# A change to a kernel

A Trainium2 kernel in raw Bass. Each change is traced through the code before it is run; then its result is given, and at the end why.

## The inputs

From the reference program:

~~~python
kernel_name = 'mk_sandwich_d1_jaxref_r8_e04fa8'
_drawn_inputs = setup_inputs
def setup_inputs(seed: int=0):
    np.random.seed(seed)
    _w = jnp.asarray
    def _L0_attn_setup():
        import jax, jax.numpy as jnp
        import numpy as np
        DIM = 256
        HIDDEN = 256
        HEADS = 4
        HD = HIDDEN // HEADS
        EPS = 1e-06
        BATCH = 4
        SEQ = 256
        key = jax.random.key(seed)
        k0, k1, k2, k3 = jax.random.split(key, 4)
        s = 0.02
        x = jax.random.normal(k0, (BATCH, SEQ, DIM), dtype=jnp.float32)
        W_in = jax.random.normal(k1, (HIDDEN, DIM), dtype=jnp.float32) * s
        W_gate = jax.random.normal(k2, (4 * HIDDEN, HIDDEN), dtype=jnp.float32) * s
        b_gate = jnp.zeros((4 * HIDDEN,), dtype=jnp.float32)
        rms_w = jnp.ones((HD,), dtype=jnp.float32)
        W_out = jax.random.normal(k3, (DIM, HIDDEN), dtype=jnp.float32) * s
        return {'x': x, 'W_in': W_in, 'W_gate': W_gate, 'b_gate': b_gate, 'rms_w': rms_w, 'W_out': W_out}
    _L0_attn_in = _L0_attn_setup()
    def _L0_ffn_setup():
        import jax, jax.numpy as jnp
        import numpy as np
        ALPHA = 1.702
        LIMIT = 7.0
        TOP_K = 4
        B, S, H = (1, 128, 256)
        E, D = (16, 256)
        key = jax.random.key(seed)
        ks = jax.random.split(key, 7)
        s = 0.02
        return {'hidden_states': jax.random.normal(ks[0], (B, S, H), dtype=jnp.float32), 'router_weight': jax.random.normal(ks[1], (E, H), dtype=jnp.float32) * s, 'router_bias': jax.random.normal(ks[2], (E,), dtype=jnp.float32) * s, 'gate_up_proj': jax.random.normal(ks[3], (E, H, 2 * D), dtype=jnp.float32) * s, 'gate_up_proj_bias': jax.random.normal(ks[4], (E, 2 * D), dtype=jnp.float32) * s, 'down_proj': jax.random.normal(ks[5], (E, D, H), dtype=jnp.float32) * s, 'down_proj_bias': jax.random.normal(ks[6], (E, H), dtype=jnp.float32) * s}
    _L0_ffn_in = _L0_ffn_setup()
    _d = {'L0_attn_x': _L0_attn_in['x'], 'L0_attn_W_in': _L0_attn_in['W_in'], 'L0_attn_W_gate': _L0_attn_in['W_gate'], 'L0_attn_b_gate': _L0_attn_in['b_gate'], 'L0_attn_rms_w': _L0_attn_in['rms_w'], 'L0_attn_W_out': _L0_attn_in['W_out'], 'L0_ffn_router_weight': _L0_ffn_in['router_weight'], 'L0_ffn_router_bias': _L0_ffn_in['router_bias'], 'L0_ffn_gate_up_proj': _L0_ffn_in['gate_up_proj'], 'L0_ffn_gate_up_proj_bias': _L0_ffn_in['gate_up_proj_bias'], 'L0_ffn_down_proj': _L0_ffn_in['down_proj'], 'L0_ffn_down_proj_bias': _L0_ffn_in['down_proj_bias']}
    _x0 = _d['L0_attn_x']
    _d['L0_attn_x'] = jax.random.normal(jax.random.fold_in(jax.random.key(seed), 1), (16, 256, 256), dtype=_x0.dtype)
    del _x0
    return _d
def setup_inputs(seed=0):
    import zlib
    import numpy as np
    out = dict(_drawn_inputs(seed))
    spreads = {'L0_attn_b_gate': (0.0, 0.1), 'L0_attn_rms_w': (1.0, 0.2)}
    factors = {}
    for name, (base, spread) in spreads.items():
        noise = np.random.default_rng([zlib.crc32(name.encode()), seed]).standard_normal(out[name].shape)
        drawn = base * np.exp(spread * noise) if base else spread * noise
        out[name] = jnp.asarray(drawn.astype(out[name].dtype))
    for name, factor in factors.items():
        out[name] = (out[name] * factor).astype(out[name].dtype)
    return out
~~~

## The kernel

This version passes the check below. Parts that the changes do not touch are left out, as marked.

~~~python
import concourse.bass as bass
from concourse import mybir
from contextlib import ExitStack
import math
import numpy as np
P = 128
BATCH, SEQ, DIM = 16, 256, 256
TOKENS = BATCH * SEQ
HEADS, HD = 4, 64
PAIRS = 2
KT = DIM // P
BLK = 512
BT = BLK // P
NBLK = TOKENS // BLK
NTILE = TOKENS // P
GATES = 4 * DIM
CHUNKS = GATES // P
E, TOPK, FF = 16, 4, 256
ROW = DIM + 2 * E
REGION = TOKENS + P
PAD0 = E * REGION
ZROWS = TOKENS * TOPK
TILES = (ZROWS + E * (P - 1)) // P
UN = 8
YU = 12
ARENA = 15136
MU = 16
NB = 3
NX = 3
A_LAG, D_LAG = 3, 4
HELD = 12
EARLY = 48
PADS_AT = 16
EARLY_AT = 4
COUNT_AT = 1
LATE = TILES - EARLY
SPARE = TILES - ZROWS // P
LIMIT, ALPHA = 7.0, 1.702
GLU_TOP = LIMIT * (1.0 + math.tanh(LIMIT * ALPHA / 2))
EXP_LOW = 40
LN_EPS, RMS_EPS = 1e-5, 1e-6
MAGIC = float(0x5F1FFFF9)
ROOT_A, ROOT_B = 0.375 * 0.703952253, 0.375 * 0.703952253 * 2.38924456
SUMS = 2
PART = 1024
PARTS_GU, PARTS_DN = E * KT * 2 * FF // PART, E * KT * DIM // PART
PARTS = PARTS_GU + PARTS_DN
GU0 = PARTS_DN + 1
SLOTS = PARTS + 2
XRING = 5
CONV_DN = ((1, 4), (1, 6), (2, 2), (2, 4), (2, 6), (3, 2), (3, 4), (3, 6))
CONV_GU = ((4, 4), (4, 6), (5, 2), (5, 4), (5, 6), (6, 2), (6, 4), (6, 6), (7, 2), (7, 4), (7, 6),
           (8, 0), (8, 2), (8, 4), (8, 5), (8, 6))
SQUARE_AT = (((0, 4),) * 2 + ((0, 5),) * 2 + ((0, 6),) * 2 + ((0, 7),) * 2
             + ((1, 2), (1, 3), (1, 3), (1, 5), (1, 5), (1, 7), (1, 7))
             + ((2, 0),) + ((2, 4),) * 3 + ((2, 5),) + ((3, 0),) + ((3, 4),) * 3)
X_BITS, A_BITS = 11, 9
C_IDENT, C_HALF, C_IOTA, C_BASE, C_DEST, C_SEL = 0, 128, 130, 146, 162, 178
C_PAD = C_SEL + 8 * P
C_SPARE = C_PAD + 2 * E
C_LEN = C_SPARE + 2 * SPARE
DUMP0 = TOKENS
B_TRI, B_ONE = 0, 128
B_LEN = 256
# ... lines 65 to 83 left out
class Link:
    def __init__(self, eng, sem):
        self.eng, self.sem, self.n = eng, sem, 0
    def __call__(self, ins, apart=False):
        ins.then_inc(self.sem, 1)
        self.n += 1
        self.eng.wait_ge(self.sem, self.n)
        if apart:
            self.eng.nop(nofuse=True)
    def send(self, ins):
        ins.then_inc(self.sem, 1)
        self.n += 1
        return self.n
    def wait(self, count):
        self.eng.wait_ge(self.sem, count)
def build(nc, x, w_in, w_gate, b_gate, rms_w, w_out, w_router, b_router, w_gu, b_gu, w_dn, b_dn,
# ... lines 100 to 102 left out
    ALU = mybir.AluOpType
    ACT = mybir.ActivationFunctionType
    AX = mybir.AxisListType.X
    ds = bass.ds
    ctx = ExitStack()
    with ctx:
        def sb(name, shape, dt=f32):
            return ctx.enter_context(nc.sbuf_tensor(name, shape, dt))
        def sem(name):
            return ctx.enter_context(nc.semaphore(name))
        routed = nc.dram_tensor("routed", [PAD0 + SPARE * P, ROW], f32, kind="Internal").ap()
        neg_mem = nc.dram_tensor("neg_mem", [E, 2 * FF], f32, kind="Internal").ap()
        bias_mem = nc.dram_tensor("bias_mem", [E, 2 * FF], f32, kind="Internal").ap()
        routed16 = routed.bitcast(f16)
        pairs = routed.rearrange("r (c two) -> (r c) two", two=2)
        sums = [nc.dram_tensor(f"sums{a}", [TOKENS + (E + SPARE) * P, DIM], f32, kind="Internal").ap() for a in range(SUMS)]
        X = sb("X", [P, XRING * BT, DIM])
        W = sb("W", [P, SLOTS * PART])
        K = sb("K", [P, C_LEN])
        KB = sb("KB", [P, B_LEN], bf16)
# ... lines 123 to 132 left out
        PS = ctx.enter_context(nc.psum_tensor("PS", [P, 8, 512], f32))
# ... lines 134 to 139 left out
        def cut(n, parts=P):
            lo = at[0]
            at[0] += n
            assert at[0] <= ARENA
            return arena[0:parts, lo:lo + n]
# ... lines 145 to 155 left out
        x2T = yn_flat.rearrange("p (k t) -> p k t", k=KT)
        WoT = cut(PAIRS * DIM).rearrange("p (k g) -> p k g", k=PAIRS)
        WrT = cut(KT * E).rearrange("p (k g) -> p k g", k=KT)
# ... lines 159 to 183 left out
        def tiny(n, dt=f32, parts=P):
            lo = sat[0]
            sat[0] += n
            assert sat[0] <= 1024
            v = small[0:parts, lo:lo + n]
            return v if dt == f32 else v.bitcast(dt)
# ... lines 190 to 198 left out
        mr1 = tiny(NTILE)
        rs = tiny(BT + BT * HEADS + BT)
        r2, mr2, mr3 = tiny(BT), tiny(BT), tiny(BT)
        rT = tiny(P, parts=BT * HEADS)
        top = tiny(BT * 8).rearrange("p (j s) -> p j s", s=8)
        topi = tiny(BT * 8, u32).rearrange("p (j s) -> p j s", s=8)
        logit = PS[:, 7, 0:BT * E].rearrange("p (j s) -> p j s", s=E)
        wexp = tiny(BT * E).rearrange("p (j s) -> p j s", s=E)
        wsum = tiny(BT)
        dest = K[:, C_DEST:C_DEST + BT]
        st4 = tiny(2 * BT * 6).rearrange("p (j s) -> p j s", s=6)
        mv4 = tiny(2 * BT * 2).rearrange("p (j s) -> p j s", s=2)
        r4, mr4 = [[tiny(2 * BT) for _ in range(2)] for _ in range(2)]
# ... lines 212 to 228 left out
        before = sb("before", [P, E], bf16)
# ... lines 230 to 250 left out
        r1_ready, r3_ready = sem("r1_ready"), sem("r3_ready")
        x2_ready, x2T_mm, x2T_ready = sem("x2_ready"), sem("x2T_mm"), sem("x2T_ready")
        log_mm, wdiff, wexp_ready = sem("log_mm"), sem("wdiff"), sem("wexp_ready")
        chosen_ready, rank_mm, before_ready = sem("chosen_ready"), sem("rank_mm"), sem("before_ready")
        slot_ready = sem("slot_ready")
        rows_sent = [sem(f"rows_sent{b}") for b in range(2)]
        rows_free = sem("rows_free")
        v_link = sem("v_link")
        cnt_mm, cols_ready = sem("cnt_mm"), sem("cols_ready")
        tab_mm, tab_ready, pad_sent = sem("tab_mm"), sem("tab_ready"), sem("pad_sent")
        x_in = [sem(f"x_in{u}") for u in range(UN)]
        x_mm, xq_ready, ident16_ready = sem("x_mm"), sem("xq_ready"), sem("ident16_ready")
        meta_in = [sem(f"meta_in{u}") for u in range(MU)]
# ... lines 264 to 275 left out
        out_v = out.rearrange("(n p) d -> p n d", p=P)
        def steps(step):
            for s in range(NBLK + 2):
                step(s)
        def block_x(b):
            return X[:, BT * (b % XRING):BT * (b % XRING + 1), :]
        def order(n):
            return PARTS_GU + n if n < PARTS_DN else n - PARTS_DN
        def place(c):
            return c - PARTS_GU if c >= PARTS_GU else GU0 + c
        def held(table, top, eng, first, n):
            _, values = nc.values_load_multi_w_load_instructions(
                table[0:1, ds(first, n)], engines=[eng], min_val=0, max_val=top,
                skip_runtime_bounds_check_because="the table holds counts, capped at the last spare tile")
            return values
        def part(j):
            return (0, j, EARLY - j) if j < EARLY else (1, j - EARLY, TILES - j)
        def acc_bank(j):
            return j % 2 if j < EARLY else (j - EARLY + 2) % 3
        def tiles(step, eng=None, name=None):
            known = []
            for j in range(TILES + D_LAG):
# ... lines 298 to 306 left out
        def source(c):
            return W[:, (place(c) + 1) * PART:(place(c) + 2) * PART]
        def halves(c):
            both = W16[:, place(c) * 2 * PART:(place(c) + 1) * 2 * PART].rearrange(
                "p (e h x) -> p h e x", e=2 if c >= PARTS_GU else 1, h=2)
            return both[:, 0, :, :], both[:, 1, :, :]
        def on(s0, lag):
            return 0 <= s0 - lag < NBLK
        @block.sync
        def _(sp):
            sp.sem_inc(rows_free, 2)
            sp.sem_inc(squared, 1)
            sp.sem_inc(y2_ready, 2)
            def load_x(b):
                sp.dma_start(block_x(b), x_v[:, BT * b:BT * (b + 1), :]).then_inc(blk_in[b], 16)
            sp.dma_start(WiT, w_in).then_inc(s_gate, 16)
            sp.dma_start(WgT, w_gate).then_inc(s_gate, 16)
# ... lines 324 to 327 left out
            sp.dma_start(WoT, w_out).then_inc(s_w, 16)
            sp.dma_start(WrT[:, 0, :], w_router[:, 0, :]).then_inc(s_w, 16)
            sp.dma_start(WrT[0:P - 1, 1, :], w_router[0:P - 1, 1, :]).then_inc(s_w, 16)
            sp.dma_start(WrT[P - 1:P, 1, :], b_router[P - 1:P, :]).then_inc(s_w, 16)
            sp.dma_start(bG, b_gate).then_inc(s_w, 16)
            sp.dma_start(rmsw, rms_w).then_inc(s_w, 16)
            sp.dma_start(brow, b_gu).then_inc(s_w, 16)
            sp.dma_start(nrow, last_rows.rearrange("o e x -> (o e) x")).then_inc(nrow_in, 16)
            sp.dma_start(r_sub, w_router[P - 1:P, KT - 1, :].to_broadcast([P, E])).then_inc(s_w, 16)
            for b in range(2, XRING):
                load_x(b)
# ... lines 339 to 348 left out
            def store_x1(t):
                sp.wait_ge(r3_ready, t + 1)
                sp.dma_start(out_v[:, BT * t:BT * (t + 1), :], block_x(t)).then_inc(x1_sent, 16)
            def ring_x(b):
                store_x1(b - XRING)
                sp.wait_ge(x1_sent, 16 * (b - XRING + 1))
                sp.wait_ge(x2_ready, b - XRING + 1)
                load_x(b)
# ... lines 357 to 373 left out
            def pad(e):
                if e == 0:
                    sp.wait_ge(tab_ready, 2)
                first = held(tab_pad, E * REGION - P, mybir.EngineType.SP, e, 1)
                sp.dma_start(routed[ds(first[0], P), :], K[:, C_PAD - DIM:C_SPARE]).then_inc(pad_sent, 16)
# ... lines 379 to 408 left out
        def _(pe):
# ... lines 410 to 417 left out
            def keep_busy(count, bank):
                for _ in range(count):
                    mm(PS[:, bank, 0:B_LEN], triB, KB[:, :], start=True, stop=True)
            def transposes_x(t):
                pe.wait_ge(xn_ready, t + 1)
                for k in range(KT):
                    for j in range(BT):
                        last = nc.tensor.transpose(PS[:, k, j * P:(j + 1) * P], xn[:, j, k * P:(k + 1) * P], ident)
                    last.then_inc(xT_mm, 1)
# ... lines 427 to 443 left out
            def rms_transpose(t):
                pe.wait_ge(rms_ready, t + 1)
                nc.tensor.transpose(PS[0:BT * HEADS, 6, P:2 * P], rs[:, BT:BT + BT * HEADS], ident).then_inc(rT_mm, 1)
            def rms_spread(t):
                if t:
                    pe.wait_ge(yn_ready, t)
                keep_busy(6, 4)
                pe.wait_ge(rT_ready, t + 1)
                for q in range(PAIRS):
                    for j in range(BT):
                        lo = C_SEL + (j * PAIRS + q) * P
                        last = mm(PS[:, 4 + q, j * P:(j + 1) * P], K[0:BT * HEADS, lo:lo + P], rT,
                                  start=True, stop=True)
                last.then_inc(rb_mm, 1)
            def out_product(t):
                pe.wait_ge(h_ready, t + 1)
                for j in range(BT):
                    for q in range(PAIRS):
                        last = mm(PS[:, 4 + j // 2, (j % 2) * DIM:(j % 2 + 1) * DIM], hT[:, q, j * P:(j + 1) * P],
                                  WoT[:, q, :], start=(q == 0), stop=(q == PAIRS - 1))
                last.then_inc(y_mm, 1)
            def transposes_x2(t):
                pe.wait_ge(x2_ready, t + 1)
                for k in range(KT):
                    for j in range(BT):
                        last = nc.tensor.transpose(PS[:, k, j * P:(j + 1) * P], x2[:, j, k * P:(k + 1) * P], ident)
                    last.then_inc(x2T_mm, 1)
            def logits(t):
                if t:
                    pe.wait_ge(slot_ready, t)
                else:
                    pe.wait_ge(wr_ready, 2)
                    pe.wait_ge(scale_ready, 1)
                pe.wait_ge(x2T_ready, 2 * t + 2)
                for j in range(BT):
                    for k in range(KT):
                        last = mm(PS[:, 7, E * j:E * (j + 1)], x2T[:, k, j * P:(j + 1) * P], WrT[:, k, :],
                                  start=(k == 0), stop=(k == KT - 1))
                last.then_inc(log_mm, 1)
            def ranks(t):
                pe.wait_ge(chosen_ready, t + 1)
                pe.wait_ge(before_ready, t + 1)
                R = PS[:, 7, 256:256 + BT * E].rearrange("p (j e) -> p j e", e=E)
                if t == EARLY_AT:
                    mm(PS[:, 7, 448:448 + E], oneB, before[:, :], start=True, stop=False)
                    mm(PS[:, 7, 448:448 + E], oneB, chosen[:, 0, :], start=False, stop=False)
                    for j in range(1, BT):
                        mm(PS[:, 7, 448:448 + E], oneB, chosen[:, j, :], start=False, stop=(j == BT - 1))
                mm(R, triB, chosen[:, :, :], start=True, stop=False)
                mm(R, oneB, before[:, :].unsqueeze(1).to_broadcast([P, BT, E]), start=False, stop=False)
                for j in range(BT - 1):
                    last = mm(R[:, j + 1:BT, :], oneB,
                              chosen[:, j:j + 1, :].to_broadcast([P, BT - 1 - j, E]),
                              start=False, stop=(j == BT - 2))
                last.then_inc(rank_mm, 1)
            def peaks(n):
                pe.wait_ge(peak_ready, n + 1)
                nc.tensor.transpose(PS[:, 7, 320:320 + P], spread, ident).then_inc(peak_mm, 1)
# ... lines 502 to 508 left out
            def step(s):
                new, mid, old = on(s, 0), on(s, 1), on(s, 2)
                for c in range(CHUNKS):
                    if (s, c) == (NBLK, 2):
                        table_rows(0)
                    if c == CHUNKS - 1 and on(s, -1):
                        transposes_x(s + 1)
                    if s and new and c == 0:
                        keep_busy(6, 6)
                    if new:
                        gates(s, c)
                    if c == 1 and mid:
                        mean_square(s - 1)
                    if (s, c) in ((1, 2), (4, 0)):
                        peaks(s // 4)
                    if c == 3 and mid:
                        rms_transpose(s - 1)
                    if c == 3 and mid:
                        rms_spread(s - 1)
                    if c == 3 and old:
                        transposes_x2(s - 2)
                    if c == 4 and old:
                        logits(s - 2)
                    if c == 4 and mid:
                        out_product(s - 1)
                    if c == 6 and old:
                        ranks(s - 2)
            pe.wait_ge(s_const, 32)
            pe.wait_ge(s_w, 16 * 8)
            pe.wait_ge(wc_copy, 4)
            transposes_x(0)
            pe.wait_ge(kb_ready, 1)
            steps(step)
            pe.wait_ge(low_done, PARTS)
            def row_transposes(j):
                pe.wait_ge(x_in[j % UN], 16 * (j // UN + 1))
# ... lines 545 to 619 left out
        def _(act):
            def copy(o, i, **kw):
                return nc.scalar.activation(o, i, ACT.Copy, **kw)
# ... lines 623 to 626 left out
            def evac_x(t):
                for k in range(KT):
                    act.wait_ge(xT_mm, 2 * t + (k + 1))
                    copy(xT[:, k, :], PS[:, k, :]).then_inc(xT_ready, 1)
            def gate_chunk(t, c):
# ... lines 632 to 639 left out
                nc.scalar.activation((g_c, g_i, g_f, g_o[t % 2])[kind][:, q, :], PS[:, 2 + c % 2, :],
                                     ACT.Exp if kind == 1 else ACT.Tanh, bias=bG[:, c:c + 1],
                                     scale=1.0 if kind < 2 else 0.5).then_inc(gate_act, 1)
                if c == 5:
                    act.wait_ge(gate_act, 8 * t + 6)
                    copy(g_f, g_f, bias=0.5, scale=0.5).then_inc(f_ready, 1)
            def norm_x(t):
                for j in range(BT):
                    n = slice(BT * t + j, BT * t + j + 1)
                    last = nc.scalar.activation(xn[:, j, :], block_x(t)[:, j, :], ACT.Identity,
                                                bias=mr1[:, n], scale=r1[:, n])
                last.then_inc(xn_ready, 1)
            def norm_x1(t):
                act.wait_ge(r3_ready, t + 1)
                if t:
                    act.wait_ge(lo_ready, t)
                for j in range(BT):
                    last = nc.scalar.activation(x2[:, j, 0:DIM - 1], block_x(t)[:, j, 0:DIM - 1],
                                                ACT.Identity, bias=mr3[:, j:j + 1], scale=rs[:, j:j + 1])
                last.then_inc(x2_ready, 1)
            def row_high(t):
                if t < 2:
                    act.wait_ge((bias_out, nrow_out)[t], 16)
                act.wait_ge(x2_ready, t + 1)
                act.wait_ge(rows_free, t + 1)
                copy(rows16[t % 2][:, :, 0:DIM], x2, scale=float(2 ** X_BITS)).then_inc(hi_ready, 1)
            def square(t):
                act.wait_ge(cell_ready, t + 1)
                if t:
                    act.wait_ge(y_mm, t)
                nc.scalar.activation(csq, cell, ACT.Square).then_inc(csq_ready, 1)
            def rms_row(t):
                act.wait_ge(rT_mm, t + 1)
                copy(rT, PS[0:BT * HEADS, 6, P:2 * P]).then_inc(rT_ready, 1)
            def tanh_c(t):
                act.wait_ge(cn_ready, t + 1)
                nc.scalar.activation(cn, cn, ACT.Tanh, scale=rmsw).then_inc(tanh_ready, 1)
            def norm_y(t):
                act.wait_ge(r2_ready, t + 1)
                if t:
                    act.wait_ge(log_mm, t)
                for j in range(BT):
                    last = nc.scalar.activation(yn[:, j, :], PS[:, 4 + j // 2, (j % 2) * DIM:(j % 2 + 1) * DIM],
                                                ACT.Identity, bias=mr2[:, j:j + 1], scale=r2[:, j:j + 1])
                last.then_inc(yn_ready, 1)
            def evac_x2(t):
                for k in range(KT):
                    act.wait_ge(x2T_mm, 2 * t + (k + 1))
                    copy(x2T[:, k, :], PS[:, k, :]).then_inc(x2T_ready, 1)
            def weights_exp(t):
                act.wait_ge(wdiff, t + 1)
                nc.scalar.activation(wexp, wexp, ACT.Exp).then_inc(wexp_ready, 1)
            def squares(n):
                c = order(n)
# ... lines 694 to 699 left out
            def high(n):
# ... lines 701 to 709 left out
                nc.scalar.activation(hi, source(c).rearrange("p (e x) -> p e x", e=2 if c >= PARTS_GU else 1), ACT.Copy,
                                     scale=w_scale[c >= PARTS_GU]).then_inc(high_done, 1)
            def weight_work(s, c):
                for n, at in enumerate(SQUARE_AT):
                    if at == (s, c):
                        squares(n)
                for n, at in enumerate(CONV_DN + CONV_GU):
                    if at == (s, c):
                        high(n)
            def step(s):
                new, mid, old = on(s, 0), on(s, 1), on(s, 2)
                for c in range(CHUNKS):
                    if c == 4 and old:
                        evac_x2(s - 2)
                    if c == 4 and mid:
                        tanh_c(s - 1)
                    if c == 0 and mid:
                        square(s - 1)
                    if c == CHUNKS - 1 and on(s, -1):
                        act.wait_ge(gate_mm, 8 * s + 8)
                        evac_x(s + 1)
                    if new:
                        gate_chunk(s, c)
                    if c == CHUNKS - 1 and mid:
                        norm_y(s - 1)
                    if c == CHUNKS - 1 and old:
                        row_high(s - 2)
                    if c == 1 and on(s, -1):
                        act.wait_ge(r1_ready, (1, 2, 3, 3, 3, 4, 5, 6)[s + 1])
                        norm_x(s + 1)
                    if c == 3 and mid:
                        rms_row(s - 1)
                    if c == 3 and old:
                        norm_x1(s - 2)
                    if c == 5 and old:
                        weights_exp(s - 2)
                    weight_work(s, c)
            act.wait_ge(r1_ready, 1)
            norm_x(0)
            evac_x(0)
            act.wait_ge(half_b, 1)
            steps(step)
            def evac_row(j):
                act.wait_ge(x_mm, j + 1)
                if j >= NX:
                    act.wait_ge(gu_mm, j + 1 - NX)
                copy(xq[j % NX].rearrange("p k t -> p (k t)"), xT16).then_inc(xq_ready, 1)
            def tile_step(j):
# ... lines 758 to 777 left out
            def evac_weights(g):
                act.wait_ge(sT_mm, g + 1)
                copy(sT[g], PS[0:E, 6 + g % 2, :]).then_inc(sT_ready, 1)
# ... lines 781 to 794 left out
        def _(pool):
            def wait(s, n):
                pool.wait_ge(s, n)
                if not isinstance(n, int):
                    pool.nop(nofuse=True)
            def scatter(t):
                b = t % 2
                per = BT * TOPK // 2
                pool.wait_ge(slot_ready, t + 1)
                pool.wait_ge(lo_ready, t + 1)
                for jk in range(BT * TOPK):
                    lane = jk % 2
                    idx = slot[b][:, jk:jk + 1].bitcast(u32)
                    pool.indirect_dma_start(routed, bass.IndirectOffsetOnAxis(ap=idx, axis=0),
                                            rows[b][:, jk // TOPK, :], None).then_inc(rows_sent[lane], 16)
                if t + 2 < NBLK:
                    for lane in range(2):
                        pool.wait_ge(rows_sent[lane], 16 * per * (t + 1))
                    pool.sem_inc(rows_free, 1)
            pool.wait_ge(nrow_out, 16)
            for e in range(E):
                if e % 2 == 0:
                    pool.wait_ge(s_moe[e // 2], 16)
                    pool.wait_ge(squared, 2 + PARTS_DN + e + 1)
                pool.dma_start(W[:, (GU0 + 1 + e) * PART:(GU0 + 2 + e) * PART].rearrange("p (k x) -> p k x", k=KT),
                               neg_mem[e:e + 1, :].unsqueeze(1).to_broadcast([P, KT, 2 * FF]),
                               accum_op=ALU.add).then_inc(minus_done, 16)
            for t in range(NBLK - 1):
                scatter(t)
            def last_row(jk):
                t = NBLK - 1
                if jk == 0:
                    pool.wait_ge(slot_ready, t + 1)
                    pool.wait_ge(lo_ready, t + 1)
                idx = slot[t % 2][:, jk:jk + 1].bitcast(u32)
                pool.indirect_dma_start(routed, bass.IndirectOffsetOnAxis(ap=idx, axis=0),
                                        rows[t % 2][:, jk // TOPK, :], None).then_inc(rows_sent[jk % 2], 16)
            for j in range(TILES):
                u = j % YU
                pool.wait_ge(meta_in[j % MU], 16 * (j // MU + 1))
                if j == 0:
                    pool.wait_ge(zero_sent, 16 * SUMS)
                pool.wait_ge(y2_ready, j + 3)
                if j >= SUMS:
                    pool.wait_ge(y_sent[(j - SUMS) % YU], 16 * ((j - SUMS) // YU + 1))
                pool.indirect_dma_start(sums[j % SUMS], bass.IndirectOffsetOnAxis(ap=dst[j % MU], axis=0),
                                        yb[u], None, compute_op=ALU.add).then_inc(y_sent[u], 16)
                if j % 2 and j // 2 < BT * TOPK:
                    last_row(j // 2)
            pool.wait_ge(x1_sent, 16 * NBLK)
            for g in range(NBLK):
                pool.wait_ge(yz_ready, g + 1)
                pool.dma_start(out_v[:, BT * g:BT * (g + 1), :], z[g], accum_op=ALU.add).then_inc(out_sent, 16)
        @block.vector
        def _(dve):
            v = nc.vector
            L = Link(dve, v_link)
# ... lines 852 to 871 left out
            def norms_x(lo, hi):
                L(v.tensor_scalar(nv[:, 0:hi - lo], mv1[:, lo:hi, 1], LN_EPS, None, ALU.add))
                newton(hi - lo, r1[:, lo:hi])
                v.scalar_tensor_tensor(mr1[:, lo:hi], mv1[:, lo:hi, 0], -1.0, r1[:, lo:hi], ALU.mult,
                                       ALU.mult).then_inc(r1_ready, 1)
# ... lines 877 to 896 left out
            def scan(t):
                dve.wait_ge(gate_act, 8 * t + 4)
                L(v.tensor_tensor(g_i, g_i, g_c, ALU.mult))
                dve.sem_inc(u_ready, 1)
                dve.wait_ge(f_ready, t + 1)
                for q in range(PAIRS):
                    for b in range(BLK // SEQ):
                        w = slice(b * SEQ, (b + 1) * SEQ)
                        last = v.tensor_tensor_scan(cell[:, q, w], g_f[:, q, w], g_i[:, q, w], 0.0,
                                                    ALU.mult, ALU.add)
                last.then_inc(cell_ready, 1)
# ... lines 908 to 916 left out
            def residual(t):
                dve.wait_ge(yn_ready, t + 1)
                L(v.tensor_tensor(block_x(t), block_x(t), yn, ALU.add))
                stats(lambda j: block_x(t)[:, j, :], mv3, LN_EPS)
            def block_norms(t, mid, old, ahead):
                if not old:
                    L(v.memset(nv[:, 0:BT], 1.0))
                if ahead:
                    L(v.tensor_scalar(nv[:, BT + BT * HEADS:2 * BT + BT * HEADS], mv1[:, BT * ahead:BT * (ahead + 1), 1],
                                      LN_EPS, None, ALU.add))
                if mid:
                    dve.wait_ge(ms_mm, t + 1)
                    L(v.tensor_scalar(nv[:, BT:BT + BT * HEADS], PS[:, 6, 0:BT * HEADS], 1.0 / HD, RMS_EPS,
                                      ALU.mult, ALU.add))
                    def done(ins):
                        ins.then_inc(rms_ready, 1)
                        dve.wait_ge(rms_ready, t + 1)
                    w = BT + BT * HEADS + (BT if ahead else 0)
                    newton(w, rs[:, 0:w], done)
                else:
                    newton(BT, rs[:, 0:BT])
                if old:
                    v.scalar_tensor_tensor(mr3, mv3[:, :, 0], -1.0, rs[:, 0:BT], ALU.mult, ALU.mult).then_inc(r3_ready, 1)
                if ahead:
                    n = slice(BT * ahead, BT * (ahead + 1))
                    L(v.tensor_copy(r1[:, n], rs[:, BT + BT * HEADS:2 * BT + BT * HEADS]))
                    v.scalar_tensor_tensor(mr1[:, n], mv1[:, n, 0], -1.0, r1[:, n], ALU.mult, ALU.mult).then_inc(r1_ready, 1)
            def y_stats(t):
                dve.wait_ge(y_mm, t + 1)
                stats(lambda j: PS[:, 4 + j // 2, (j % 2) * DIM:(j % 2 + 1) * DIM], mv2, 4 * LN_EPS)
            def y_norm(done=r2_ready):
                a, b, y, x = na[:, 0:BT], nb_[:, 0:BT], ny[:, 0:BT], nv[:, 0:BT]
                L(v.tensor_scalar(y.bitcast(i32), x.bitcast(i32), -0.5, MAGIC, ALU.mult, ALU.add))
                L(v.tensor_tensor(a, y, y, ALU.mult))
                L(v.scalar_tensor_tensor(b, a, -ROOT_A, x, ALU.mult, ALU.mult))
                L(v.scalar_tensor_tensor(y, b, ROOT_B, y, ALU.add, ALU.mult))
                L(v.tensor_tensor(a, y, y, ALU.mult))
                L(v.scalar_tensor_tensor(b, a, 64.0 / 9, x, ALU.mult, ALU.mult))
                L(v.scalar_tensor_tensor(a, b, -10.0 / 3, b, ALU.add, ALU.mult))
                L(v.scalar_tensor_tensor(r2, a, 5.0, y, ALU.add, ALU.mult))
                v.scalar_tensor_tensor(mr2, mv2[:, :, 0], -1.0, r2, ALU.mult, ALU.mult).then_inc(done, 1)
            def scale_cell(t):
                dve.wait_ge(rb_mm, t + 1)
                v.tensor_tensor(cn, cell, PS[:, 4:6, :], ALU.mult).then_inc(cn_ready, 1)
            def hidden(t):
                dve.wait_ge(tanh_ready, t + 1)
                v.scalar_tensor_tensor(hT, g_o[t % 2], 1.0, cn, ALU.add, ALU.mult).then_inc(h_ready, 1)
            JK = [P, BT, TOPK, E]
            def choose(t):
                dve.wait_ge(log_mm, t + 1)
                for j in range(BT):
                    last = v.max(top[:, j, :], logit[:, j, :])
                L(last, True)
                for j in range(BT):
                    last = v.max_index(topi[:, j, :], top[:, j, :], logit[:, j, :])
                L(last)
                v.tensor_tensor(wexp, logit, top[:, :, 0:1].to_broadcast([P, BT, E]), ALU.subtract).then_inc(wdiff, 1)
                L(v.tensor_tensor(oh[:, :, :, :], K[:, C_IOTA:C_IOTA + E].unsqueeze(1).unsqueeze(1).to_broadcast(JK),
                                  topi[:, :, 0:TOPK].unsqueeze(3).to_broadcast(JK), ALU.is_equal))
                with nc.allow_low_precision("counts up to four are exact in bfloat16"):
                    v.tensor_reduce(chosen[:, :, :], oh[:, :, :, :].rearrange("p j k e -> p j e k"), AX,
                                    ALU.add).then_inc(chosen_ready, 1)
            def row_low(t):
                dve.wait_ge(hi_ready, t + 1)
                v.scalar_tensor_tensor(rows16[t % 2][:, :, DIM:2 * DIM], x2, float(2 ** X_BITS),
                                       rows16[t % 2][:, :, 0:DIM], ALU.mult, ALU.subtract).then_inc(lo_ready, 1)
            def row_tails(t):
                Wb = Wd[:, ds(BT * t, BT), :]
                tails = rows[t % 2][:, :, DIM:ROW].rearrange("p j (e two) -> p j e two", two=2)
                v.tensor_scalar(tails[:, :, :, 0].bitcast(i32), dest.unsqueeze(2).to_broadcast([P, BT, E]),
                                float(BLK * t), None, ALU.add)
                dve.wait_ge(wexp_ready, t + 1)
                dve.wait_ge(chosen_ready, t + 1)
                L(v.tensor_tensor(wexp, wexp, chosen[:, :, :], ALU.mult))
                L(v.tensor_reduce(wsum, wexp, AX, ALU.add))
                L(v.reciprocal(wsum, wsum))
                L(v.tensor_tensor(Wb, wexp, wsum.unsqueeze(2).to_broadcast([P, BT, E]), ALU.mult))
                L(v.tensor_scalar(tails[:, :, :, 1], Wb, 0.5, None, ALU.mult))
            def slots(t):
                dve.wait_ge(rank_mm, t + 1)
                L(v.tensor_tensor(slot_e[:, :, :], PS[:, 7, 256:256 + BT * E].rearrange("p (j e) -> p j e", e=E),
                                  K[:, C_BASE:C_BASE + E].unsqueeze(1).to_broadcast([P, BT, E]), ALU.add))
                if t == EARLY_AT:
                    L(v.tensor_copy(cnt_i, PS[:, 7, 448:448 + E]))
                L(v.tensor_tensor(prod[:, :, :, :], oh[:, :, :, :],
                                  slot_e[:, :, :].unsqueeze(2).to_broadcast(JK), ALU.mult))
                with nc.allow_low_precision("one term of a sum is not zero, and it is an integer"):
                    v.tensor_reduce(slot[t % 2].rearrange("p (j k) -> p j k", k=TOPK), prod[:, :, :, :], AX,
                                    ALU.add).then_inc(slot_ready, 1)
                L(v.tensor_reduce(mstep[:, :], chosen[:, :, :].rearrange("p j e -> p e j"), AX, ALU.add))
                v.tensor_tensor(before[:, :], before[:, :], mstep[:, :], ALU.add).then_inc(before_ready, 1)
            def peak_row(which):
                lo, hi = ((0, PARTS_GU), (PARTS_GU, PARTS))[which]
                dve.wait_ge(squared, 1 + (PARTS_DN if which else PARTS))
                L(v.tensor_reduce(peak, ssq[:, lo:hi], AX, ALU.max))
                v.tensor_copy(spread, peak.to_broadcast([P, P])).then_inc(peak_ready, 1)
            def scales(which):
                dve.wait_ge(peak_mm, 2 - which)
                L(v.tensor_reduce(peak_all, PS[:, 7, 320:320 + P], AX, ALU.max))
                room = 1 if which else 4
                L(v.tensor_scalar(expo, peak_all.bitcast(i32), 23, None, ALU.logical_shift_right))
                L(v.tensor_scalar(expo, expo, room, None, ALU.add))
                L(v.tensor_scalar(expo, expo, 1, None, ALU.logical_shift_right))
                L(v.tensor_scalar(expo, expo, EXP_LOW, None, ALU.max))
                def power(o, sign, exponent):
                    return v.tensor_scalar(o.bitcast(i32), expo, sign * 2.0 ** 23, exponent * 2.0 ** 23, ALU.mult, ALU.add)
                if which == 0:
                    power(w_scale[0], -1, 205)
                    power(gu_inv, 1, 49 - X_BITS)
                    power(act_scale, 1, 49 - X_BITS + A_BITS)
                    L(power(gu_one, -1, 205 + X_BITS))
                    v.tensor_scalar(gu_lo, gu_one, 1.0 - LIMIT, None, ALU.mult)
                    v.tensor_scalar(glu_hi, gu_one, GLU_TOP, None, ALU.mult)
                    v.tensor_scalar(tanh_scale, gu_inv, ALPHA / 2, None, ALU.mult)
                    v.tensor_tensor(act_scale, act_scale, gu_inv, ALU.mult)
                    L(v.tensor_scalar(gu_hi, gu_one, 1.0 + LIMIT, None, ALU.mult))
                else:
                    power(w_scale[1], -1, 205)
                    L(power(y_inv, 1, 49 - A_BITS))
                dve.sem_inc(scale_ready, 1)
            lows = [0]
            def low():
                n = lows[0]
                lows[0] += 1
                dve.wait_ge(high_done, n + 1)
                hi, lo = halves(order(n))
                e = 2 if order(n) >= PARTS_GU else 1
                v.scalar_tensor_tensor(lo, source(order(n)).rearrange("p (e x) -> p e x", e=e), w_scale[e - 1],
                                       hi, ALU.mult, ALU.subtract).then_inc(low_done, 1)
            def table_cols(h):
                full = mstep[:, :]
                L(v.tensor_scalar(cnt_i, cnt_i, 7, None, ALU.logical_shift_right))
                L(v.tensor_copy(full, cnt_i))
                if h:
                    L(v.tensor_tensor(full, full, taken[:, 0:E], ALU.subtract))
                L(v.tensor_tensor_scan(ends, zero[:, 0:E], full, 0.0, ALU.add, ALU.add))
                if h:
                    L(v.scalar_tensor_tensor(rise, full, -float(P), rise, ALU.mult, ALU.add))
                else:
                    L(v.tensor_scalar(rise, full, -float(P), float(REGION), ALU.mult, ALU.add))
                L(v.tensor_scalar(passed, ends, nth, None, ALU.is_le))
                L(v.tensor_reduce(cols[:, 1:2], passed, AX, ALU.add))
                L(v.tensor_tensor(passed, passed, rise, ALU.mult))
                L(v.tensor_reduce(row_sum, passed, AX, ALU.add))
                if h:
                    L(v.tensor_scalar(cols[:, 1:2], cols[:, 1:2], float(E - 1), None, ALU.min))
                    L(v.tensor_scalar(cols[:, 0:1], row_sum, from_row, float(PAD0 + (SPARE - 1) * P), ALU.add, ALU.min))
                else:
                    L(v.scalar_tensor_tensor(cols[:, 0:1], nth, float(P), row_sum, ALU.mult, ALU.add))
                dve.sem_inc(cols_ready, 1)
            def left_over():
                L(v.memset(taken, 0.0))
                L(v.tensor_scalar(ends, ends, float(EARLY), None, ALU.min))
                L(v.tensor_copy(taken[:, 0:1], ends[:, 0:1]))
                L(v.tensor_tensor(taken[:, 1:E], ends[:, 1:E], ends[:, 0:E - 1], ALU.subtract))
                L(v.tensor_tensor(rise, taken[:, 1:E + 1], taken[:, 0:E], ALU.subtract))
                L(v.tensor_scalar(rise, rise, float(P), float(REGION), ALU.mult, ALU.add))
                L(v.tensor_tensor(from_row, taken[:, 0:1], nth, ALU.add))
                L(v.tensor_scalar(from_row, from_row, float(P), None, ALU.mult))
            def table_ints(h):
                n = LATE if h else EARLY
                row_at, e_at = [PS[0:1, 2, P + i * P:P + i * P + n] for i in range(2)]
                dve.wait_ge(tab_mm, h + 1)
                v.tensor_copy(tab_e[h][:, :], e_at)
                L(v.tensor_scalar(e_base[:, 0:n], e_at, float(DIM // 2), None, ALU.add))
                v.tensor_copy(tab_row[h][:, :], row_at)
                v.scalar_tensor_tensor(tab_m[h][:, :], row_at, float(ROW // 2), e_base[:, 0:n], ALU.mult,
                                       ALU.add).then_inc(tab_ready, 1)
            def step(s):
                mid, old = on(s, 1), on(s, 2)
                if mid:
                    scan(s - 1)
                if s == 1:
                    peak_row(1)
                if s == 4:
                    scales(0)
                if old:
                    residual(s - 2)
                if on(s, 3):
                    row_low(s - 3)
                if s in (2, 3, 4, 5, 6, 7, 8):
                    low()
                ahead = s + 2 if XRING <= s + 2 < NBLK else 0
                if ahead:
                    dve.wait_ge(blk_in[ahead], 16)
                    stats_x(ahead)
                if mid or old:
                    block_norms(s - 1, mid, old, ahead)
                if s == 1:
                    scales(1)
                if on(s, 3):
                    row_tails(s - 3)
                if s in (2, 3, 5, 6, 7, 8):
                    low()
                if s == 8:
                    low()
                if s == NBLK + 1:
                    slots(s - 3)
                if mid:
                    scale_cell(s - 1)
                    if on(s, 3):
                        slots(s - 3)
                    hidden(s - 1)
                if s == 8:
                    low()
                if s == NBLK:
                    table_ints(0)
                if old:
                    choose(s - 2)
                if s in (1, 2, 3, 4, 5, 6, 7, 8):
                    low()
                if mid:
                    y_stats(s - 1)
                    y_norm()
                if s == 3:
                    peak_row(0)
                if s == 8:
                    low()
                if s == EARLY_AT + 3:
                    table_cols(0)
                    left_over()
                if s == NBLK + 1:
                    row_low(s - 2)
                    row_tails(s - 2)
                    slots(s - 2)
                    assert lows[0] == PARTS
            steps(step)
            def a_low(j):
                dve.wait_ge(ah_ready, j + 1)
                v.scalar_tensor_tensor(al[j % 2], PS[:, 4 + j % 2, 0:FF].rearrange("p (k t) -> p k t", k=KT),
                                       act_scale, ah[j % 2], ALU.mult, ALU.subtract).then_inc(al_ready, 1)
            def tile_step(j):
                if 0 <= j - A_LAG < TILES:
# ... lines 1150 to 1191 left out
def kernel(**inputs):
# ... lines 1193 to 1195 left out
    def tiles_of(w):
        return np.ascontiguousarray(w.reshape(-1, P, w.shape[-1]).transpose(1, 0, 2))
# ... lines 1198 to 1203 left out
    arrays = {
# ... lines 1205 to 1208 left out
        "rms_w": np.ascontiguousarray(np.tile(a["L0_attn_rms_w"], 2).reshape(P, 1)),
# ... lines 1210 to 1221 left out
    args = [nc.dram_tensor(n, v.shape, f32, kind="ExternalInput").ap() for n, v in arrays.items()]
    out = nc.dram_tensor("out", [TOKENS, DIM], f32, kind="ExternalOutput").ap()
# ... lines 1224 to 1227 left out
~~~

## The check

Each version is built for the chip and then run in the instruction-level simulator with its race detector on. The run must end, and the outputs must be finite and agree with the reference within bounds. A version can fail by a data race, a semaphore race, a deadlock, NaN or inf, wrong values, a read of memory that it has not written, or a refusal by the build. The simulator fills memory that was never written with NaN and refuses most reads of bytes that still belong to an earlier tile. The race detector takes semaphore waits and drains, with what follows from them, as order. Queue order serves between TensorE's matmuls and transposes, except in the row-tile case below; on another engine it does not order a compute instruction's write after an earlier compute instruction's read, whatever the distance. It also counts as data races, when nothing orders them, two engines on one PSUM bank and 32-partition quadrant, reads included; two matmuls from different row tiles of one tiling mode into one bank and quadrant; and two Pool instructions in which different Q7 cores both read or both write the same 16 partitions, the cores being counted from each operand's start partition. A wait on an engine's compute instruction covers its earlier compute instructions. Most reads of SBUF or PSUM bytes last written under another tensor's name are refused, padding included.

## Change 1, to the kernel above

~~~diff
--- before.py
+++ after.py
@@ -30,9 +30,9 @@
 A_LAG, D_LAG = 3, 4
 HELD = 12
 EARLY = 48
-PADS_AT = 16
+PADS_AT = 24
 EARLY_AT = 4
-COUNT_AT = 1
+COUNT_AT = 8
 LATE = TILES - EARLY
 SPARE = TILES - ZROWS // P
 LIMIT, ALPHA = 7.0, 1.702
@@ -50,7 +50,7 @@
 XRING = 5
 CONV_DN = ((1, 4), (1, 6), (2, 2), (2, 4), (2, 6), (3, 2), (3, 4), (3, 6))
 CONV_GU = ((4, 4), (4, 6), (5, 2), (5, 4), (5, 6), (6, 2), (6, 4), (6, 6), (7, 2), (7, 4), (7, 6),
-           (8, 0), (8, 2), (8, 4), (8, 5), (8, 6))
+           (8, 0), (8, 1), (8, 2), (8, 3), (9, 0))
 SQUARE_AT = (((0, 4),) * 2 + ((0, 5),) * 2 + ((0, 6),) * 2 + ((0, 7),) * 2
              + ((1, 2), (1, 3), (1, 3), (1, 5), (1, 5), (1, 7), (1, 7))
              + ((2, 0),) + ((2, 4),) * 3 + ((2, 5),) + ((3, 0),) + ((3, 4),) * 3)
@@ -254,7 +254,6 @@
         chosen_ready, rank_mm, before_ready = sem("chosen_ready"), sem("rank_mm"), sem("before_ready")
         slot_ready = sem("slot_ready")
         rows_sent = [sem(f"rows_sent{b}") for b in range(2)]
-        rows_free = sem("rows_free")
         v_link = sem("v_link")
         cnt_mm, cols_ready = sem("cnt_mm"), sem("cols_ready")
         tab_mm, tab_ready, pad_sent = sem("tab_mm"), sem("tab_ready"), sem("pad_sent")
@@ -314,7 +313,6 @@
             return 0 <= s0 - lag < NBLK
         @block.sync
         def _(sp):
-            sp.sem_inc(rows_free, 2)
             sp.sem_inc(squared, 1)
             sp.sem_inc(y2_ready, 2)
             def load_x(b):
@@ -470,7 +468,7 @@
                     last.then_inc(x2T_mm, 1)
             def logits(t):
                 if t:
-                    pe.wait_ge(slot_ready, t)
+                    pe.wait_ge(chosen_ready, t)
                 else:
                     pe.wait_ge(wr_ready, 2)
                     pe.wait_ge(scale_ready, 1)
@@ -527,12 +525,20 @@
                         rms_spread(s - 1)
                     if c == 3 and old:
                         transposes_x2(s - 2)
-                    if c == 4 and old:
-                        logits(s - 2)
-                    if c == 4 and mid:
-                        out_product(s - 1)
-                    if c == 6 and old:
-                        ranks(s - 2)
+                    if s < NBLK:
+                        if c == 4 and old:
+                            logits(s - 2)
+                        if c == 4 and mid:
+                            out_product(s - 1)
+                        if c == 6 and old:
+                            ranks(s - 2)
+                if s == NBLK:
+                    out_product(NBLK - 1)
+                    logits(NBLK - 2)
+                if s == NBLK + 1:
+                    ranks(NBLK - 2)
+                    logits(NBLK - 1)
+                    ranks(NBLK - 1)
             pe.wait_ge(s_const, 32)
             pe.wait_ge(s_w, 16 * 8)
             pe.wait_ge(wc_copy, 4)
@@ -661,7 +667,9 @@
                 if t < 2:
                     act.wait_ge((bias_out, nrow_out)[t], 16)
                 act.wait_ge(x2_ready, t + 1)
-                act.wait_ge(rows_free, t + 1)
+                if t >= 2:
+                    for lane in range(2):
+                        act.wait_ge(rows_sent[lane], 16 * (BT * TOPK // 2) * (t - 1))
                 copy(rows16[t % 2][:, :, 0:DIM], x2, scale=float(2 ** X_BITS)).then_inc(hi_ready, 1)
             def square(t):
                 act.wait_ge(cell_ready, t + 1)
@@ -744,11 +752,34 @@
                     if c == 5 and old:
                         weights_exp(s - 2)
                     weight_work(s, c)
+            def next_to_last():
+                s = NBLK
+                square(s - 1)
+                rms_row(s - 1)
+                norm_x1(s - 2)
+                weight_work(s, 0)
+                tanh_c(s - 1)
+                evac_x2(s - 2)
+                for c in range(1, 4):
+                    weight_work(s, c)
+                row_high(s - 2)
+                norm_y(s - 1)
+            def last():
+                s = NBLK + 1
+                norm_x1(s - 2)
+                weights_exp(s - 3)
+                evac_x2(s - 2)
+                weight_work(s, 0)
+                weights_exp(s - 2)
+                row_high(s - 2)
             act.wait_ge(r1_ready, 1)
             norm_x(0)
             evac_x(0)
             act.wait_ge(half_b, 1)
-            steps(step)
+            for s in range(NBLK):
+                step(s)
+            next_to_last()
+            last()
             def evac_row(j):
                 act.wait_ge(x_mm, j + 1)
                 if j >= NX:
@@ -804,13 +835,11 @@
                 pool.wait_ge(lo_ready, t + 1)
                 for jk in range(BT * TOPK):
                     lane = jk % 2
+                    if t or jk >= 2:
+                        pool.wait_ge(rows_sent[lane], 16 * (per * t + jk // 2))
                     idx = slot[b][:, jk:jk + 1].bitcast(u32)
                     pool.indirect_dma_start(routed, bass.IndirectOffsetOnAxis(ap=idx, axis=0),
                                             rows[b][:, jk // TOPK, :], None).then_inc(rows_sent[lane], 16)
-                if t + 2 < NBLK:
-                    for lane in range(2):
-                        pool.wait_ge(rows_sent[lane], 16 * per * (t + 1))
-                    pool.sem_inc(rows_free, 1)
             pool.wait_ge(nrow_out, 16)
             for e in range(E):
                 if e % 2 == 0:
@@ -1094,7 +1123,7 @@
                     residual(s - 2)
                 if on(s, 3):
                     row_low(s - 3)
-                if s in (2, 3, 4, 5, 6, 7, 8):
+                if s in (2, 3, 4, 5, 6, 7):
                     low()
                 ahead = s + 2 if XRING <= s + 2 < NBLK else 0
                 if ahead:
@@ -1106,41 +1135,61 @@
                     scales(1)
                 if on(s, 3):
                     row_tails(s - 3)
-                if s in (2, 3, 5, 6, 7, 8):
+                if s in (2, 3, 5, 6, 7):
                     low()
-                if s == 8:
-                    low()
-                if s == NBLK + 1:
-                    slots(s - 3)
                 if mid:
                     scale_cell(s - 1)
                     if on(s, 3):
                         slots(s - 3)
                     hidden(s - 1)
-                if s == 8:
-                    low()
-                if s == NBLK:
-                    table_ints(0)
                 if old:
                     choose(s - 2)
-                if s in (1, 2, 3, 4, 5, 6, 7, 8):
+                if s >= 1:
                     low()
                 if mid:
                     y_stats(s - 1)
                     y_norm()
                 if s == 3:
                     peak_row(0)
-                if s == 8:
-                    low()
                 if s == EARLY_AT + 3:
                     table_cols(0)
                     left_over()
-                if s == NBLK + 1:
-                    row_low(s - 2)
-                    row_tails(s - 2)
-                    slots(s - 2)
-                    assert lows[0] == PARTS
-            steps(step)
+            def next_to_last():
+                s = NBLK
+                scan(s - 1)
+                residual(s - 2)
+                row_low(s - 3)
+                block_norms(s - 1, True, True, 0)
+                row_tails(s - 3)
+                low()
+                slots(s - 3)
+                scale_cell(s - 1)
+                low()
+                hidden(s - 1)
+                table_ints(0)
+                low()
+                low()
+                y_stats(s - 1)
+                y_norm()
+                row_low(s - 2)
+            def last():
+                s = NBLK + 1
+                residual(s - 2)
+                block_norms(s - 1, False, True, 0)
+                choose(s - 3)
+                low()
+                row_tails(s - 3)
+                slots(s - 3)
+                low()
+                choose(s - 2)
+                row_low(s - 2)
+                row_tails(s - 2)
+                slots(s - 2)
+                assert lows[0] == PARTS
+            for s in range(NBLK):
+                step(s)
+            next_to_last()
+            last()
             def a_low(j):
                 dve.wait_ge(ah_ready, j + 1)
                 v.scalar_tensor_tensor(al[j % 2], PS[:, 4 + j % 2, 0:FF].rearrange("p (k t) -> p k t", k=KT),
~~~

### Trace

1. Hunks in order.
- `PADS_AT` 16→24 and `COUNT_AT` 1→8: uses lie in omitted lines.
- `CONV_GU`: last five places become (8,0),(8,1),(8,2),(8,3),(9,0).
- `rows_free` is deleted, with SP's initial increment of 2, ACT's wait and Pool's increments.
- `logits(t)`, t>0: `slot_ready >= t` becomes `chosen_ready >= t`; it writes PSUM bank 7.
- PE tail: logits, out_product and ranks are reordered for s=8 and 9.
- `row_high`: waits on `rows_sent[lane]`.
- ACT: `next_to_last()` and `last()` replace steps 8 and 9.
- `scatter`: a wait per lane before each row DMA.
- DVE: the `low()` places change and the tail is written out.

2. Do the conversion counts still meet? `PARTS_GU` = 16·2·512/1024 = 16 and `PARTS_DN` = 8, so `PARTS` is 24. `CONV_GU` has 2+3+3+3+5 = 16 entries, and with `CONV_DN` 24. DVE lows before step 8: 6 (s=2..7), 5 (s=2,3,5,6,7), 7 (s=1..7), which is 18. `next_to_last` adds 4 and `last` adds 2, giving 24. `assert lows[0] == PARTS` holds. ACT highs before step 8 number 8+11 = 19, four more come in step 8 and one in step 9. DVE's lows 19 to 22 and 23, 24 each find their high issued in time: the 20th high stands before `tanh_c(7)`, and the second low in the tail precedes `hidden(7)` without being needed by that high.

3. Are row buffers still protected without `rows_free`? Each block sends 8 rows per lane. For t=2, ACT waits each lane for 16·8·1 = 128, all of scatter(0). For t=7 it waits for 768, all of scatter(5), which used the same buffer. In scatter, lane 0 at t=0, jk=2 waits for 16; at t=1, jk=0 for 128; at t=6, jk=15 lane 1 waits for 16·(48+7) = 880. Thus one DMA per lane is in flight and a threshold cannot be filled by a later DMA. Scatter(6) does not wait on ACT's t=8, which does not exist. `row_high` at t=2 does not precede anything scatter(0) needs. This exchange is sound.

4. Does the tail deadlock? At s=8 DVE runs scan(7), residual(6), row_low(5), block_norms, slots(5), scale_cell(7), hidden(7). PE has issued the rms work and transposes_x2(6), then out_product(7), then logits(6), whose `chosen_ready >= 6` was met by choose(5) in step 7. ACT's evac_x2(6) gives `x2T_ready` 14. DVE y_stats(7) gets `y_mm` 8; norm_y(7) needs `r2_ready` 8 and `log_mm` 7, both reachable. row_low(6) gets `hi_ready` 7 from row_high(6). At s=9 residual(7) gets `yn_ready` 8, norm_x1(7) gets `r3_ready` 8 and `lo_ready` 7. choose(6) gives `wdiff` 7, weights_exp(6) feeds row_tails(6), ranks(6) gets `chosen_ready` 7 and `before_ready` 7. Then logits(7), choose(7), ranks(7), slots(7). No cycle appears in the printed lines.

5. What did `slot_ready` protect? `slots(t)` on DVE reads `PS[:, 7, 256:256 + BT * E]`. `logits(t)` on PE writes `PS[:, 7, E * j:E * (j + 1)]`. Columns differ (0:64 against 256:320), but bank 7 and all four quadrants are shared. The Trainium skill's PSUM page says accesses by two engines to one bank and quadrant collide even at disjoint columns. The old wait put slots(t-1)'s read before logits(t).

6. Does `chosen_ready >= t` give the same order? It is incremented by choose(t-1). At s=3, logits(1) waits `chosen_ready >= 1`, met by choose(0) in DVE's step 2. slots(0) runs in DVE's step 3, after block_norms(2) and scale_cell(2). choose(0) precedes slots(0), so this wait does not cover it.

7. Does another wait cover slots(0) before logits(1)? logits(1) needs `x2T_ready >= 4`, from ACT's evac_x2(1). That needs transposes_x2(1), hence `x2_ready` 2 from norm_x1(1), hence `r3_ready` 2 and `lo_ready` 1. DVE raises `r3_ready` inside block_norms and `lo_ready` in row_low(0), both ahead of slots(0). ACT's evac_x2(1) at c=4 stands before tanh_c(2), and even tanh_c(2) needs only `cn_ready`, raised in scale_cell before slots(0).

8. Could out_product supply the edge? It waits on `h_ready` from hidden(2), which follows slots(0). But for s<8 PE issues `logits(s - 2)` before `out_product(s - 1)` in c=4, so PE's queue puts the useful wait after the access. `before_ready` is waited on in ranks(1) at c=6, also later. rms_spread(2) waits `yn_ready` 2, from the previous step. The body of gates is partly omitted; its printed partner gate_chunk for c≤4 is on ACT ahead of or beside these operations. The shown ACT order contains no wait on slots(0), and DVE's own order puts `slot_ready` and `before_ready` after the read.

9. Does the pair actually meet? slots(0)'s read waits only `rank_mm >= 1`, from ranks(0) in step 2, and DVE queue order. After block_norms DVE also does row_tails(0), a low and scale_cell(2), while ACT and PE do norm_x1(1), transposes and evacuation. Neither side waits for the other. A middle trip, s=5, repeats it: slots(2) against logits(3), with `chosen_ready >= 3` met in step 4.

10. The last trips differ. At s=8 out_product(7) precedes logits(6), so `h_ready` 8 covers slots(5). At s=9, logits(7) follows ranks(6) and waits `chosen_ready >= 7`, met by choose(6). slots(6) comes afterwards on DVE, behind a low and row_tails(6), so the unordered pair returns. PE can write bank 7 while slots(6) reads it.

11. Remaining places: `table_rows`, and the uses of `COUNT_AT` and `PADS_AT`, are omitted and not guessed at. New `row_high` waits concern legal semaphores and add no operands. choose(7) overwrites `oh`, `chosen` and `wexp` only after slots(6) on DVE, and its reads of logits wait on `log_mm` 8.

12. Weighing: counts, row buffers and the tail's progress close. The fault left is the lost order between DVE's read of bank 7 in slots(t-1) and PE's write of bank 7 in logits(t), first at t=1 in step 3. A missing happens-before edge is expected to be reported by the detector as a PSUM bank data race. Values would be likely right otherwise, since the columns are disjoint.

Verdict before the run: it fails with a data race (chance of passing: 6 in 100).

### Result

The version failed with a data race.

~~~text
PsumBankConflict: PSUM bank conflict (core 0): PE WRITE(PS) and the earlier DVE READ(PS) both use PSUM bank 7, partitions 0-31, and nothing orders them: the earlier instruction is DVE instruction #231 and engine PE is only synchronized with DVE instructions through #220.
Prior Instruction I-18674 : DVE TensorTensor wait:S[rank_mm]>=1 out=[dt.float32@slot_e_set:[[64, 128], [1, 64]]] in=[dt.float32@PS_set+3840:[[4096, 128], [1, 64]], dt.float32@K_set+146:[[1264, 128], [0, 4], [1, 16]]] op=AluOpType.add  update:S[v_link]++1
Current Instruction I-2900 :  PE Matmult wait:S[x2T_ready]>=4 out=[dt.float32@PS_set+3584:[[4096, 128], [1, 16]]] in=[dt.float32@arena_set+12800:[[15136, 128], [1, 16]], dt.float32@arena_set+11264:[[15136, 128], [1, 128]]] start_tensor_calc=True stop_tensor_calc=False tile_size=(128, 128) tile_position=(0, 0) 
~~~

## Trying a fix

Steps 5 to 10 found this. DVE #231 is slots(0) reading bank 7 (`rank_mm>=1`); the PE Matmult is logits(1) (`x2T_ready>=4`), synchronized only through #220. logits(t) must follow slots(t-1), so `slot_ready >= t` returns, which also covers logits(7).

~~~diff
--- before.py
+++ after.py
@@ -469,5 +469,5 @@
             def logits(t):
                 if t:
-                    pe.wait_ge(chosen_ready, t)
+                    pe.wait_ge(slot_ready, t)
                 else:
                     pe.wait_ge(wr_ready, 2)
~~~

`slot_ready` is raised after slots(t-1) has read bank 7, so logits(t) is ordered in every trip. No cycle arises: slots(5) needs ranks(5), and slots(6) needs ranks(6), which PE issues before logits(7). The conversion counts and row waits stay as traced. The remaining risk is a second fault in the rewritten tail or in the left-out uses of `COUNT_AT` and `PADS_AT`; a pass remains the likelier outcome. Chance of passing: 82 in 100.

The patched version passed the check.

The run confirms that one wait closes the reported pair and that the check finds no other fault, in the left-out lines included; the patched version was not run on a chip. The patch cures the fault and keeps the rest of the change. It gives up the overlap of `logits(t)` with `slots(t-1)`, `logits(7)` behind `slots(6)` included. Pointing `logit` and the matmuls of `logits` at a bank free at that time would be another place to mend, but before the tail the printed lines use all eight banks within a step.

## Why change 1 failed

The rule is in the check's statement and in the Trainium skill's PSUM page: two engines on one bank and quadrant conflict even at disjoint columns, unless something orders their accesses. Before the change, `slot_ready`, raised after the read in `slots(t-1)`, held back `logits(t)`. A chip is exposed too: if the accesses overlap in time, the skill page gives `PSUM_COLLISION` and mostly wrong read data. No chip run is shown.

The trace in hindsight. Steps 5 to 9 decided it: the lost `slot_ready` order, the search for another covering wait, and the pair `slots(0)` and `logits(1)`, exactly as reported. The counts recompute: 18 + 4 + 2 lows, 19 + 4 + 1 highs, thresholds 128, 768 and 880.

Step 12's "Values would be likely right otherwise, since the columns are disjoint" does not carry over to a chip, where a colliding read mostly returns wrong data even at disjoint columns.

Step 8 calls the body of `gates` partly omitted, but none of it is printed; the result settles that doubt: nothing there orders the pair. Step 10's second conflict, `slots(6)` with `logits(7)`, was not reached by the failing run; in the patched version the same wait, at t = 7, orders it. The patched version's pass also settles that the tail of step 4 ends without a deadlock, with that wait in it.

To carry over. When a PE wait on a DVE semaphore is moved to an earlier increment, find every DVE read or write of the same PSUM bank and quadrant between the two increments, at any columns, and check that another wait issued before the PE write covers it.
